# A change to a kernel

A Trainium2 kernel in raw Bass. Each change is traced through the code before it is run; then its result is given, and at the end why.

## The inputs

From the reference program:

~~~python
kernel_name = 'mk_gnn_ffn_d1_gnn_r8_481e9d'
~~~

The reference program's inputs, by name, type and shape:

~~~text
x: float32 [12500, 256]
src: int32 [200000]
dst: int32 [200000]
edge_weight: float32 [200000]
L0_gnn_W1: float32 [256, 256]
L0_gnn_b1: float32 [256]
L0_gnn_W2: float32 [256, 256]
L0_gnn_b2: float32 [256]
L0_ffn_W1: float32 [256, 1024]
L0_ffn_b1: float32 [1024]
L0_ffn_Wg: float32 [1024, 8]
L0_ffn_bg: float32 [8]
L0_ffn_Wd: float32 [8, 1024, 256]
L0_ffn_bd: float32 [8, 256]
~~~

## The kernel

This version passes the check below. Parts that the changes do not touch are left out, as marked.

~~~python
import concourse.bass as bass
from concourse import mybir
from contextlib import ExitStack
P = 128
def bass_gnn_then_routed_ffn(
    nc: bass.Bass,
    x: bass.AP,
    src: bass.AP,
    dst: bass.AP,
    edge_weight: bass.AP,
    gnn_W1: bass.AP,
    gnn_b1: bass.AP,
    gnn_W2: bass.AP,
    gnn_b2: bass.AP,
    ffn_W1: bass.AP,
    ffn_b1: bass.AP,
    ffn_Wg: bass.AP,
    ffn_bg: bass.AP,
    ffn_Wd: bass.AP,
    ffn_bd: bass.AP,
    out: bass.AP,
):
    f32, i32 = mybir.dt.float32, mybir.dt.int32
    ALU, ACT, AX = mybir.AluOpType, mybir.ActivationFunctionType, mybir.AxisListType
    N, C = x.shape
    E = dst.shape[0]
    HID = ffn_W1.shape[1]
    NX = ffn_Wg.shape[1]
    KC = C // P
    KH = HID // P
    T = 4
    GE = T * P
    W = 96
    SLOTS = 8
    HALF = SLOTS // 2
    ITERS = -(-E // (GE * SLOTS))
    NG = ITERS * SLOTS
    NH = NG // HALF
    NB = -(-N // P)
    LAST = N - (NB - 1) * P
    NPAD = NB * P
    DEPTH = 3
    AGG = NPAD + W
    GCH = -(-NG // P)
    TBL = NG + 8
    FULL_ROWS = E // GE
    LAST_EDGES = E - FULL_ROWS * GE
    BODY = (GCH - 1) * P
    TAILG = NG - BODY
    NT = NB + NX - 1
    REG = NPAD + NX * P
    QB = 4
    PAY = HID + C
    FAR = float(1 << 22)
    EPS = 1e-5
    KWIN = (N - 1) // W
    LNC = NB // T
    LNI = LNC // SLOTS
    LTAIL = NB - LNC * T
    assert NX * REG < (1 << 22) and NT * P <= REG and 0 < TAILG <= 32 and FULL_ROWS > BODY
    assert LNC == LNI * SLOTS and LTAIL == 2 and NT % QB == 1 and NB % 2 == 0 and NH < P
    xn_d = nc.dram_tensor("xn_scratch", [N, C], f32, kind="Internal").ap()
    h1_d = nc.dram_tensor("h1_scratch", [NPAD, C], f32, kind="Internal").ap()
    pay_d = nc.dram_tensor("pay_scratch", [NPAD, PAY], f32, kind="Internal").ap()
    list_d = nc.dram_tensor("list_scratch", [NX * REG, 2], i32, kind="Internal").ap()
    gtab_d = nc.dram_tensor("group_scratch", [2, GCH * P], i32, kind="Internal").ap()
    ctx = ExitStack()
    with ctx:
        def sb(name, shape, dt=f32):
            return ctx.enter_context(nc.sbuf_tensor(name, shape, dt))
        def ps(name, shape):
            return ctx.enter_context(nc.psum_tensor(name, shape, f32))
        def sem(name):
            return ctx.enter_context(nc.semaphore(name))
        aggT = sb("aggT", [P, KC, AGG])
# ... lines 76 to 80 left out
        S = sb("S", [P, 2, T, W])
# ... lines 82 to 87 left out
        w1 = sb("w1", [P, KC, HID])
        wgate = sb("wgate", [P, KH, NX])
        b1col = sb("b1col", [P, KH])
        brow = sb("brow", [1, 2 * C + NX])
        ident = sb("ident", [P, P])
        ones = sb("ones", [P, P])
        before = sb("before", [P, P])
# ... lines 95 to 100 left out
        zeros = sb("zeros", [P, KC, P])
# ... lines 102 to 105 left out
        HT = work[:, 0:HID].rearrange("p (k n) -> p k n", k=KH)
        hid = work[:, HID:2 * HID].rearrange("p (k n) -> p k n", k=KH)
        payh = work[:, 2 * HID:3 * HID]
        w0 = 3 * HID
        xnT = work[:, w0:w0 + C].rearrange("p (k n) -> p k n", k=KC)
        xn2, x1, xb = (work[:, w0 + C * n:w0 + C * (n + 1)] for n in (1, 2, 3))
        helu, hout = payh[:, 0:C], payh[:, C:2 * C]
        eneg = sb("eneg", [P, C])
        esum = sb("esum", [P, C])
        bstat = sb("bstat", [P, 6])
        bmv = sb("bmv", [P, 2])
        bstd = sb("bstd", [P, 2])
        LG = sb("LG", [P, NB + DEPTH, NX])
        epsc = sb("epsc", [P, 1])
# ... lines 120 to 129 left out
        RW = GCH * GE
        def table(n, dt=f32):
            v = flat[:, n * RW:(n + 1) * RW]
            return (v if dt is f32 else v.bitcast(dt)).rearrange("p (c e) -> p c e", c=GCH)
        rdst_i, rsrc_i, rwgt, rdst, rsrc, rrel = table(0, i32), table(1, i32), table(2), table(3), table(4), table(5)
        def gvec(n, dt=f32):
            v = flat[:, 6 * RW + n * GCH:6 * RW + (n + 1) * GCH]
            return v if dt is f32 else v.bitcast(dt)
        def grow(n, dt=f32):
            v = work[0:1, n * GCH * P:(n + 1) * GCH * P]
            return v if dt is f32 else v.bitcast(dt)
        rflat = rows[:, :, :, :].rearrange("p s t c -> p (s t c)")
        def gate(n):
            return rflat[:, n * NB * NX:(n + 1) * NB * NX].rearrange("p (b e) -> p b e", e=NX)
        def per_node(n):
            return rflat[:, 7 * NB * NX + n * NB:7 * NB * NX + (n + 1) * NB]
# ... lines 146 to 151 left out
        HTx = work[:, 0:2 * HID].rearrange("p (b k n) -> p b k n", b=2, k=KH)
        assert o2 + QB * C + QB * PAY <= KC * AGG and 6 * RW + 8 * GCH <= KC * AGG
        assert 8 * GCH * P <= 16 * C and 7 * NB * NX + 12 * NB <= SLOTS * T * C
        pA = ps("pA", [P, 2, 512])
        pZ = ps("pZ", [P, 512])
        pT = ps("pT", [P, 512])
        pB = ps("pB", [P, 1024])
        pC = ps("pC", [P, 1024])
        pOV = pZ[:, C:C + KC * W]
        pLG = pT[:, C:C + NX]
        block = ctx.enter_context(nc.Block())
        s_held = {e.engine: sem(f"held_{n}") for n, e in
                  (("sync", nc.sync), ("pool", nc.gpsimd), ("dve", nc.vector), ("act", nc.scalar))}
        s_const = sem("constants_ready")
        NCONST = 12
        s_rows_clear = sem("edge_rows_padded")
# ... lines 168 to 188 left out
        s_blkclear = sem("aggT_block_cleared")
# ... lines 190 to 197 left out
        s_ovc = [sem(f"overflow_window_moved_{l}") for l in range(2)]
        s_stage = [sem(f"block_staged_{l}") for l in range(2)]
        s_z = [sem(f"Z_ready_{l}") for l in range(2)]
        s_zexp = [sem(f"Z_exp_ready_{l}") for l in range(2)]
        s_zneg = [sem(f"Z_negative_part_{l}") for l in range(2)]
        s_elu = [sem(f"elu_ready_{l}") for l in range(2)]
        s_free = [sem(f"elu_store_done_{l}") for l in range(2)]
        s_eln = [sem(f"elu_step_{l}") for l in range(2)]
        s_h1st = sem("h1_stored")
        s_x1st = sem("x1_stored")
        s_xb = sem("x_block_loaded")
        s_tick = sem("dve_tick_step")
        s_var2 = sem("block_variance_ready")
        s_std2 = sem("block_std_ready")
        s_xn2 = sem("block_normalised")
        s_xT = sem("block_transposed")
        s_xTc = sem("block_transpose_copied")
        s_hT = sem("hidden_ready")
        s_hb = sem("hidden_biased")
        s_gelu = sem("hidden_activated")
        s_log = sem("logits_ready")
        s_lg = sem("logits_copied")
        s_hback = sem("hidden_transposed_back")
        s_payc = sem("hidden_rows_copied")
        s_payst = sem("hidden_rows_stored")
        s_payfree = sem("hidden_rows_store_done")
# ... lines 224 to 242 left out
        def need(eng, semaphore, value):
            if isinstance(value, int) and value < 1:
                return
            eng.wait_ge(semaphore, value)
        def hold(eng, semaphore, value):
            if isinstance(value, int) and value < 1:
                return
            eng.wait_ge(semaphore, value)
            if not isinstance(value, int):
                eng.sem_inc(s_held[eng.engine], 1)
        class Steps:
            def __init__(self, eng, semaphore):
                self.eng, self.sem, self.base, self.n = eng, semaphore, 0, 0
            def then(self, ins, own=False):
                self.n += 1
                ins.then_inc(self.sem, 1)
                (hold if own else need)(self.eng, self.sem, self.base + self.n)
        def within(value, low, high):
            return nc.s_assert_within(value, low, high, skip_runtime_bounds_check_because=
                                      "windows end at the group's largest dst, which is below the number of nodes")
        def runs(eng, count):
            yield 0
            with eng.Fori(1, count - 1) as i:
                yield i
            yield count - 1
        def ticks(eng, h, tick):
            g = HALF * h + HALF - 2
            start = eng.value_load(regs[0:1, bass.ds(g, 1), 3], min_val=0, max_val=NB)
            end = eng.value_load(regs[0:1, bass.ds(g + 1, 1), 3], min_val=0, max_val=NB)
            with eng.If(start < end):
                with eng.Fori(start, end) as j:
                    tick(nc.s_assert_within(j, 0, NB - 1, skip_runtime_bounds_check_because=
                                            "the table's last end is the number of blocks"))
        @block.sync
        def _(sp):
            def x_chunk(c):
                return x[bass.ds(c * (T * P), T * P), :].rearrange("(t p) f -> p t f", p=P)
            def xn_chunk(c):
                return xn_d[bass.ds(c * (T * P), T * P), :].rearrange("(t p) f -> p t f", p=P)
            AHEAD = SLOTS - 2
# ... lines 283 to 294 left out
            for i in runs(sp, LNI):
                for s in range(SLOTS):
                    c = SLOTS * i + s
                    to = (s + AHEAD) % SLOTS
                    if not isinstance(i, int) or c + AHEAD <= LNC:
                        need(sp, s_xst[to], 16 * (i + 1 if s >= 2 else i))
                        if isinstance(i, int) and c + AHEAD == LNC:
                            sp.dma_start(rows[:, to, 0, :], x[LNC * T * P:(NB - 1) * P, :]).then_inc(s_xin[to], 16)
                            sp.dma_start(rows[0:LAST, to, 1, :], x[(NB - 1) * P:N, :]).then_inc(s_xin[to], 16)
                        else:
                            sp.dma_start(rows[:, to, :, :], x_chunk(c + AHEAD)).then_inc(s_xin[to], 16)
# ... lines 306 to 311 left out
            sp.dma_start(xn_d[LNC * T * P:(NB - 1) * P, :], rows[:, 0, 0, :]).then_inc(s_xst[0], 16)
            sp.dma_start(xn_d[(NB - 1) * P:N, :], rows[0:LAST, 0, 1, :]).then_inc(s_xst[0], 16)
            for to, frm in ((wg1, gnn_W1), (wg2, gnn_W2), (w1, ffn_W1), (wgate, ffn_Wg)):
                sp.dma_start(to[:, :, :], frm.rearrange("(k p) n -> p k n", p=P)).then_inc(s_w, 16)
            for at, frm in ((0, gnn_b1), (C, gnn_b2), (2 * C, ffn_bg)):
                sp.dma_start(brow[0:1, at:at + frm.shape[0]], frm.rearrange("(a n) -> a n", a=1)).then_inc(s_w, 16)
            with nc.allow_non_contiguous_dma(reason="1024 bias values, once"):
                sp.dma_start(b1col[:, :], ffn_b1.rearrange("(k p) -> p k", p=P)).then_inc(s_w, 16)
            sp.wait_ge(s_const, NCONST)
            for e in range(NX):
                sp.dma_start(list_d[e * REG:(e + 1) * REG, :].rearrange("(p n) a -> p n a", p=P), fill[:, :, :])\
                  .then_inc(s_fill, 16)
            sp.sem_inc(s_free[0], 1)
            with sp.Fori(0, NB) as b:
                sp.wait_ge(s_elu[0], b + 2)
                sp.dma_start(h1_d[bass.ds(b * P, P), :], hout).then_inc(s_h1st, 16)
                sp.wait_ge(s_h1st, 16 * (b + 1))
                sp.sem_inc(s_free[0], 1)
            sp.sem_inc(s_free[1], 1)
            sp.sem_inc(s_payfree, 1)
            sp.wait_ge(s_elu[1], 1)
            sp.dma_start(xb, x[0:P, :]).then_inc(s_xb, 16)
            def hidden_rows(b):
                sp.wait_ge(s_payc, b + DEPTH + 2)
                sp.dma_start(pay_d[bass.ds(b * P, P), 0:HID], payh).then_inc(s_payst, 16)
                sp.wait_ge(s_payst, 16 * (b + 1))
                sp.sem_inc(s_payfree, 1)
            def x1_rows(b, nxt):
                sp.wait_ge(s_elu[1], b + 2)
                sp.dma_start(pay_d[bass.ds(b * P, P), HID:PAY], x1).then_inc(s_x1st, 16)
                if nxt:
                    nxt()
                sp.wait_ge(s_x1st, 16 * (b + 1))
                sp.sem_inc(s_free[1], 1)
            def load_x(b):
                sp.dma_start(xb, x[bass.ds(b * P, P), :]).then_inc(s_xb, 16)
            for b in range(DEPTH):
                x1_rows(b, lambda: load_x(b + 1))
                sp.wait_ge(s_payc, b + 2)
                sp.sem_inc(s_payfree, 1)
            with sp.Fori(DEPTH, NB - 2) as b:
                x1_rows(b, lambda: load_x(b + 1))
                hidden_rows(b - DEPTH)
            x1_rows(NB - 2, lambda: sp.dma_start(xb[0:LAST, :], x[(NB - 1) * P:N, :]).then_inc(s_xb, 16))
            hidden_rows(NB - 2 - DEPTH)
            x1_rows(NB - 1, None)
            for b in range(NB - 1 - DEPTH, NB):
                hidden_rows(b)
            sp.wait_ge(s_stage[1], NB + 1)
            for k in range(KH):
                sp.dma_start(wdk[:, k, :].rearrange("p (x c) -> p x c", x=NX),
                             ffn_Wd[:, k * P:(k + 1) * P, :].rearrange("x p c -> p x c")).then_inc(s_wd, 16)
            sp.dma_start(bd, ffn_bd.rearrange("x (a c) -> a (x c)", a=1)).then_inc(s_wd, 16)
            def load_ids(t, q):
                at = sp.value_load(etab[0:1, 1, bass.ds(t, 1)], min_val=0, max_val=NX * REG - P)
                sp.dma_start(ids[:, q, :], list_d[bass.ds(at, P), :]).then_inc(s_ids[q], 16)
# ... lines 368 to 382 left out
        def _(pool):
# ... lines 384 to 394 left out
            for to, pattern, base, per_lane in ((iota_w, [[1, W]], 0, 0), (woff, [[W, KWIN + 1]], 0, 0),
                                                (prefer, [[-1, NX]], NX, 0), (first, [[REG, NX]], 0, 0),
                                                (tnum, [[1, NT]], 0, 0), (node, [[P, NB]], 0, 1)):
                pool.iota(to[:, :], pattern, base=base, channel_multiplier=per_lane,
                          allow_small_or_imprecise_dtypes=True).then_inc(s_const, 1)
            pool.memset(fill[:, :, 0], N).then_inc(s_const, 1)
            pool.memset(fill[:, :, 1], 0).then_inc(s_const, 1)
            pool.memset(zeros[:, :, :], 0.0).then_inc(s_const, 1)
            pool.wait_ge(s_gvec, 1)
            with nc.allow_non_contiguous_dma(reason="512 values each, once"):
# ... lines 405 to 409 left out
            for i in runs(pool, LNI):
                for s in range(SLOTS):
                    c = SLOTS * i + s
                    hold(pool, s_nmr, c + 1)
                    pool.tensor_scalar(rows[:, s, T - 1, :], rows[:, s, T - 1, :], mv[:, s % 2, T - 1, 0:1],
                                       rstd[:, s % 2, T - 1:T], ALU.subtract, ALU.mult).then_inc(s_np, 1)
                if isinstance(i, int) and i == 0:
                    pool.wait_ge(s_tcopied, 3 * GCH)
                    pool.memset(aggT[:, 0, :], 0.0).then_inc(s_aggclear, 1)
                if isinstance(i, int) and i == LNI - 1:
                    pool.memset(aggT[:, 1, :], 0.0).then_inc(s_aggclear, 1)
            for layer, source in ((0, xn_d), (1, h1_d)):
                if layer == 0:
# ... lines 423 to 437 left out
            with pool.Fori(0, NB // 2) as i:
                for b2 in range(2):
                    hold(pool, s_place, 2 * i + b2 + 1)
                    pool.indirect_dma_start(list_d, bass.IndirectOffsetOnAxis(pstage[:, b2:b2 + 1], 0),
                                            nstage[:, b2, :], None,
                                            bounds_check=NX * REG - 1, oob_is_err=False).then_inc(s_list[b2], 16)
            pool.wait_ge(s_payst, 16 * NB)
            pool.wait_ge(s_x1st, 16 * NB)
            pool.wait_ge(s_stage[1], NB + 1)
            def gather(i, q):
                hold(pool, s_ids[q], 16 * (i + 1))
                pool.indirect_dma_start(payx[:, q, :], None, pay_d,
                                        bass.IndirectOffsetOnAxis(ids[:, q, 0:1], 0)).then_inc(s_pg[q], 16)
            def scatter(t, q):
                hold(pool, s_o, t + 3)
                pool.indirect_dma_start(out, bass.IndirectOffsetOnAxis(ids[:, q, 0:1], 0), obuf[:, q, :],
                                        None, bounds_check=N - 1, oob_is_err=False).then_inc(s_out[q], 16)
            LEAD = QB - 1
            for q in range(LEAD):
# ... lines 457 to 466 left out
        def _(act):
            for n in range(3 * GCH):
# ... lines 469 to 471 left out
                act.activation((tdst, tsrc, twgt)[n // GCH][:, :, c * P:c * P + cnt],
                               pB[:, (n % 2) * 512:(n % 2 + 1) * 512].rearrange("p (t g) -> p t g", t=T)[:, :, 0:cnt],
                               ACT.Copy).then_inc(s_tcopied, 1)
            def root(c, par, n):
                act.wait_ge(s_var, c + 1)
                act.activation(std[:, par, 0:n], mv[:, par, 0:n, 1], ACT.Sqrt, bias=epsc[:, :]).then_inc(s_std, 1)
            def normalise(c, slot, par, n):
                act.wait_ge(s_nmr, c + 1)
                for t in range(1, max(n - 1, 2)):
                    last = act.activation(rows[:, slot, t, :], rows[:, slot, t, :], ACT.Identity,
                                          bias=nmr[:, par, t:t + 1], scale=rstd[:, par, t:t + 1])
                last.then_inc(s_na, 1)
# ... lines 484 to 494 left out
            act.wait_ge(s_const, NCONST)
            def stage_block(layer, j, h):
                act.wait_ge(s_add[layer], HALF * (h + 1) + 2)
                hold(act, s_z[layer], j + 1)
                act.activation(stage[:, :, :], aggT[:, :, bass.ds(j * P, P)], ACT.Copy).then_inc(s_stage[layer], 1)
            def exponent(layer, j):
                act.wait_ge(s_z[layer], j + 2)
                act.wait_ge(s_elu[layer], j + 1)
                act.activation(zneg[:, :], pZ[:, 0:C], ACT.Relu, scale=-1.0).then_inc(s_zneg[layer], 1)
                act.wait_ge(s_zneg[layer], j + 1)
                act.activation(zexp[:, :], zneg[:, :], ACT.Exp, scale=-1.0).then_inc(s_zexp[layer], 1)
            def tick1(j, h):
                stage_block(0, j, h)
                hold(act, s_stage[0], j + 2)
                act.activation(aggT[:, :, bass.ds(j * P, P)], zeros[:, :, :], ACT.Copy).then_inc(s_blkclear, 1)
                exponent(0, j)
            def tick2(j, h, real=True):
                act.wait_ge(s_var2, j + 1)
                act.wait_ge(s_xn2, j + 1)
                act.activation(bstd[:, 0:1], bmv[:, 1:2], ACT.Sqrt, bias=epsc[:, :]).then_inc(s_std2, 1)
                if real:
                    stage_block(1, j, h)
                act.wait_ge(s_hb, j + 1)
                act.wait_ge(s_hback, j + 1)
                act.activation(HT, hid, ACT.Gelu).then_inc(s_gelu, 1)
                if real:
                    exponent(1, j)
                act.wait_ge(s_hback, j + 2)
                act.wait_ge(s_payfree, j + 1)
                act.activation(payh, pC[:, :], ACT.Copy).then_inc(s_payc, 1)
            for sm in (s_stage[0], s_zexp[0], s_stage[1], s_zexp[1], s_std2, s_gelu, s_payc):
                act.sem_inc(sm, 1)
            for layer in range(2):
                def stage_idx(g, s):
                    act.activation(idx[:, s, :], tsrc[:, :, bass.ds(g, 1)].rearrange("p t g -> p (t g)"),
                                   ACT.Copy).then_inc(s_idx[layer], 1)
                if layer:
                    for s in range(SLOTS):
# ... lines 533 to 535 left out
                for i in runs(act, ITERS):
                    for s in range(SLOTS):
                        if not isinstance(i, int) or i < ITERS - 1:
                            hold(act, s_gath[layer][s], 16 * T * (i + 1))
                            stage_idx(SLOTS * i + SLOTS + s, s)
                        if s % HALF == HALF - 1:
                            h = 2 * i + s // HALF
                            ticks(act, h, lambda j: (tick1, tick2)[layer](j, h))
            for j in range(NB, NB + DEPTH):
                tick2(j, None, real=False)
            act.wait_ge(s_dlog, 1)
            act.activation(gate(1), gate(0), ACT.Exp).then_inc(s_gexp, 1)
            def copy_half(t, b2):
                act.wait_ge(s_eT, t + 1)
                act.wait_ge(s_y, t + 1)
                act.activation(HTx[:, b2, 0:KH // 2, :],
                               (pB, pC)[b2][:, 0:512].rearrange("p (k n) -> p k n", k=KH // 2),
                               ACT.Copy).then_inc(s_eTa, 1)
            with act.Fori(0, NT // 2) as i:
                for b2 in range(2):
# ... lines 556 to 558 left out
        def _(dve):
# ... lines 560 to 567 left out
            LO, HI, D, Q = gvec(0), gvec(1), gvec(2), gvec(3)
# ... lines 569 to 587 left out
            def statistics(c, slot, par, n):
                for t in range(n):
                    last = v.bn_stats(stats[:, par, t, :], rows[:, slot, t, :])
                lnc.then(last, own=True)
                for t in range(n):
                    last = v.bn_aggr(mv[:, par, t, :], stats[:, par, t, :])
                last.then_inc(s_var, 1)
            def scales(c, slot, par, n):
                dve.wait_ge(s_std, c + 1)
                lnc.then(v.reciprocal(rstd[:, par, 0:n], std[:, par, 0:n]))
                v.scalar_tensor_tensor(out=nmr[:, par, 0:n], in0=mv[:, par, 0:n, 0], scalar=-1.0,
                                       in1=rstd[:, par, 0:n], op0=ALU.mult, op1=ALU.mult).then_inc(s_nmr, 1)
                v.tensor_scalar(rows[:, slot, 0, :], rows[:, slot, 0, :], mv[:, par, 0, 0:1], rstd[:, par, 0:1],
                                ALU.subtract, ALU.mult).then_inc(s_nd, 1)
            for i in runs(dve, LNI):
                first_chunk = isinstance(i, int) and i == 0
# ... lines 604 to 636 left out
            tc.then(v.tensor_copy(R[:, 0:NH], A[:, 1:NH + 1]))
            tc.then(v.tensor_scalar(R[:, 0:NH], R[:, 0:NH], 7, None, ALU.arith_shift_right))
            ends = regs[0:1, :, 3].rearrange("o (h g) -> o h g", g=HALF)
            tc.then(v.tensor_copy(ends[:, :, HALF - 1], R[:, 0:NH]))
            tc.then(v.tensor_copy(ends[:, 1:NH, HALF - 2], R[:, 0:NH - 1]))
            tc.then(v.memset(work[:, :], 0.0))
            v.memset(bmv[:, :], 1.0).then_inc(s_regs, 1)
            for sm in (s_xn2, s_hb, s_elu[0], s_elu[1], s_var2, s_xTc, s_lg):
                dve.sem_inc(sm, 1)
            dve.sem_inc(s_o, 2)
            dve.wait_ge(s_const, NCONST)
            dve.wait_ge(s_tcopied, 3 * GCH)
            dve.wait_ge(s_tbl_clear, 3)
            dve.wait_ge(s_regs, 1)
            dve.wait_ge(s_aggclear, 2)
            def build_S(layer, g, half):
                dve.wait_ge(s_mm[layer], g + (SLOTS - 1))
                for t in range(T):
                    last = v.tensor_scalar(S[:, half, t, :], iota_w[:, :], tdst[:, t, bass.ds(g, 1)],
                                           twgt[:, t, bass.ds(g, 1)], ALU.is_equal, ALU.mult)
                last.then_inc(s_S[layer], 1)
            def add_group(layer, g, half):
                ws = dve.value_load(regs[0:1, bass.ds(g, 1), 0], min_val=0, max_val=NG * P)
                we = dve.value_load(regs[0:1, bass.ds(g, 1), 1], min_val=0, max_val=NG * P)
                base = dve.value_load(regs[0:1, bass.ds(g, 1), 2], min_val=0, max_val=N - 1)
                hold(dve, s_add[layer], g + 2)
                with dve.If(ws < we):
                    with dve.Fori(ws, we) as w:
                        k = within(w - ws + 1, 1, KWIN)
                        v.tensor_scalar(cur[:, :], tdst[:, :, bass.ds(g, 1)].rearrange("p t g -> p (t g)"),
                                        woff[:, bass.ds(k, 1)], None, ALU.subtract).then_inc(s_ovc[layer], 1)
                        dve.wait_ge(s_ovc[layer], w + 1)
                        for t in range(T):
                            last = v.tensor_scalar(Sov[:, t, :], iota_w[:, :], cur[:, t:t + 1],
                                                   twgt[:, t, bass.ds(g, 1)], ALU.is_equal, ALU.mult)
                        last.then_inc(s_ovS[layer], 1)
                        dve.wait_ge(s_ovmm[layer], w + 1)
                        at = within(base + k * W, 0, N - 1)
                        far = aggT[:, :, bass.ds(at, W)]
                        v.tensor_tensor(far, far, pOV.rearrange("p (k n) -> p k n", k=KC), ALU.add)\
                         .then_inc(s_ovadd[layer], 1)
                        hold(dve, s_ovadd[layer], w + 1)
                dve.wait_ge(s_mm[layer], g + 1 + SLOTS)
                to = aggT[:, :, bass.ds(base, W)]
                v.tensor_tensor(to, to, pA[:, half, 0:KC * W].rearrange("p (k n) -> p k n", k=KC), ALU.add)\
                 .then_inc(s_add[layer], 1)
            def elu(layer, j, to):
                dve.wait_ge(s_zexp[layer], j + 2)
                v.tensor_scalar(eneg[:, :], zexp[:, :], -1.0, None, ALU.add).then_inc(s_eln[layer], 1)
                dve.wait_ge(s_free[layer], j + 1)
                dve.wait_ge(s_eln[layer], j + 1)
                return v.scalar_tensor_tensor(out=to, in0=pZ[:, 0:C], scalar=0.0, in1=eneg[:, :],
                                              op0=ALU.max, op1=ALU.add)
            def tick1(j):
                elu(0, j, hout).then_inc(s_elu[0], 1)
            bc = Steps(dve, s_tick)
            def tick2(j, real=True):
                bc.base, bc.n = 3 * j if real else 2 * NB + j, 0
                dve.wait_ge(s_std2, j + 2)
                bc.then(v.reciprocal(bstd[:, 1:2], bstd[:, 0:1]))
                dve.wait_ge(s_xT, j + 1)
                v.tensor_scalar(xn2, x1, bmv[:, 0:1], bstd[:, 1:2], ALU.subtract, ALU.mult).then_inc(s_xn2, 1)
                if real:
                    bc.then(elu(1, j, esum[:, :]))
                    dve.wait_ge(s_xb, 16 * (j + 1))
                    v.tensor_tensor(x1, esum[:, :], xb, ALU.add).then_inc(s_elu[1], 1)
                    dve.wait_ge(s_elu[1], j + 2)
                    bc.then(v.bn_stats(bstat[:, :], x1), own=True)
                    v.bn_aggr(bmv[:, :], bstat[:, :]).then_inc(s_var2, 1)
                dve.wait_ge(s_hT, j + 2)
                dve.wait_ge(s_gelu, j + 2)
                v.tensor_tensor(hid, pB[:, :].rearrange("p (k n) -> p k n", k=KH),
                                b1col[:, :].unsqueeze(2).to_broadcast([P, KH, P]), ALU.add).then_inc(s_hb, 1)
                dve.wait_ge(s_xT, j + 2)
                v.tensor_copy(xnT, pT[:, 0:C].rearrange("p (k n) -> p k n", k=KC)).then_inc(s_xTc, 1)
                dve.wait_ge(s_log, j + 2)
                v.tensor_copy(LG[:, bass.ds(j, 1), :].rearrange("p b e -> p (b e)"), pLG).then_inc(s_lg, 1)
            for layer in range(2):
                if layer:
                    dve.wait_ge(s_blkclear, NB)
                    dve.wait_ge(s_w, 8 * 16)
                dve.sem_inc(s_add[layer], 2)
                build_S(layer, 0, 0)
                with dve.Fori(0, ITERS) as i:
                    for s in range(SLOTS):
                        g = SLOTS * i + s
                        build_S(layer, g + 1, (s + 1) % 2)
                        add_group(layer, g, s % 2)
                        if s % HALF == HALF - 1:
                            ticks(dve, 2 * i + s // HALF, (tick1, tick2)[layer])
            for j in range(NB, NB + DEPTH):
                if j > NB:
                    dve.sem_inc(s_var2, 1)
                tick2(j, real=False)
            gc = Steps(dve, s_gate)
            dve.wait_ge(s_lg, NB + DEPTH + 1)
            dve.wait_ge(s_mm[1], NG + SLOTS)
            lg = LG[:, DEPTH:DEPTH + NB, :]
            DL, EX, SC, OH, CNT, INC, PL = (gate(n) for n in range(7))
            MX, EM, SM, RS, GATE, SMX, VAL, AT, FARV, PLACE = (per_node(n) for n in range(10))
            def wide(a):
                return a.unsqueeze(2).to_broadcast([P, NB, NX])
            def across(a):
                return a.unsqueeze(1).to_broadcast([P, NB, NX])
            gc.then(v.tensor_reduce(MX, lg, axis=AX.X, op=ALU.max))
            v.tensor_tensor(DL, lg, wide(MX), ALU.subtract).then_inc(s_dlog, 1)
            gc.then(v.tensor_scalar(VAL, node[:, :], float(N), None, ALU.is_lt))
            gc.then(v.tensor_scalar(FARV, VAL, -FAR, FAR, ALU.mult, ALU.add))
# ... lines 745 to 749 left out
            gc.then(v.tensor_tensor(SC, SC, wide(SMX), ALU.is_equal))
            v.tensor_tensor(OH, SC, wide(VAL), ALU.mult).then_inc(s_oh, 1)
            gc.then(v.tensor_reduce(SM, EX, axis=AX.X, op=ALU.add))
            gc.then(v.reciprocal(RS, SM))
            gc.then(v.tensor_tensor(GATE, EM, RS, ALU.mult))
            dve.wait_ge(s_rank, 1)
            HB = NB // 2
# ... lines 757 to 771 left out
            def stage_places(b, b2):
                v.tensor_copy(pstage[:, b2:b2 + 1], PLACE[:, bass.ds(b, 1)])
                v.tensor_copy(nstage[:, b2, 0:1], node[:, bass.ds(b, 1)])
                v.tensor_copy(nstage[:, b2, 1:2].bitcast(f32), GATE[:, bass.ds(b, 1)]).then_inc(s_place, 1)
# ... lines 776 to 805 left out
            def copy_half(t, b2):
                dve.wait_ge(s_eT, t + 1)
                v.tensor_copy(HTx[:, b2, KH // 2:KH, :],
                              (pB, pC)[b2][:, 512:1024].rearrange("p (k n) -> p k n", k=KH // 2)).then_inc(s_eTd, 1)
            def output(t, q, need_out):
                dve.wait_ge(s_y, t + 3)
                need_out()
                v.scalar_tensor_tensor(out=obuf[:, q, :], in0=pA[:, q % 2, 0:C], scalar=ids[:, q, 1:2].bitcast(f32),
                                       in1=payx[:, q, HID:PAY], op0=ALU.mult, op1=ALU.add).then_inc(s_o, 1)
            copy_half(0, 0)
            for q in range(QB):
                copy_half(q + 1, (q + 1) % 2)
                output(q, q, lambda: None)
            with dve.Fori(1, NT // QB) as i:
                for q in range(QB):
                    t = QB * i + q
                    copy_half(t + 1, (q + 1) % 2)
                    output(t, q, lambda: dve.wait_ge(s_out[q], 16 * i))
            output(NT - 1, 0, lambda: dve.wait_ge(s_out[0], 16 * (NT // QB)))
        @block.tensor
        def _(pe):
# ... lines 827 to 847 left out
            def products(slot, Sx, to, semaphore):
                for k in range(KC):
                    for t in range(T):
                        last = mm(to[:, k * W:(k + 1) * W], rows[:, slot, t, k * P:(k + 1) * P], Sx[:, t, :],
                                  start=(t == 0), stop=(t == T - 1))
                last.then_inc(semaphore, 1)
            def z_part(layer, j):
                wg, bat = ((wg1, 0), (wg2, C))[layer]
                pe.wait_ge(s_stage[layer], j + 2)
                pe.wait_ge(s_elu[layer], j + 1)
                mm(pZ[:, 0:C], ones[0:1, :], brow[0:1, bat:bat + C], start=True, stop=False)
                for k in range(KC):
                    last = mm(pZ[:, 0:C], stage[:, k, :], wg[:, k, :], start=False, stop=(k == KC - 1))
                last.then_inc(s_z[layer], 1)
            def tick1(j):
                z_part(0, j)
            def tick2(j, real=True):
                pe.wait_ge(s_xTc, j + 1)
                pe.wait_ge(s_hb, j + 1)
                for m in range(KH):
                    for k in range(KC):
                        last = mm(pB[:, m * P:(m + 1) * P], w1[:, k, m * P:(m + 1) * P], xnT[:, k, :],
                                  start=(k == 0), stop=(k == KC - 1))
                last.then_inc(s_hT, 1)
                pe.wait_ge(s_xn2, j + 2)
                for k in range(KC):
                    last = nc.tensor.transpose(pT[:, k * P:(k + 1) * P], xn2[:, k * P:(k + 1) * P], ident[:, :])
                last.then_inc(s_xT, 1)
                if real:
                    z_part(1, j)
                pe.wait_ge(s_gelu, j + 2)
                pe.wait_ge(s_xTc, j + 2)
                pe.wait_ge(s_lg, j + 1)
                mm(pLG, ones[0:1, :], brow[0:1, 2 * C:2 * C + NX], start=True, stop=False)
                for m in range(KH):
                    last = mm(pLG, HT[:, m, :], wgate[:, m, :], start=False, stop=(m == KH - 1))
                last.then_inc(s_log, 1)
                pe.wait_ge(s_payc, j + 1)
                for m in range(KH):
                    last = nc.tensor.transpose(pC[:, m * P:(m + 1) * P], HT[:, m, :], ident[:, :])
                last.then_inc(s_hback, 1)
            pe.wait_ge(s_w, 8 * 16)
            for layer in range(2):
                pe.sem_inc(s_mm[layer], SLOTS)
                with pe.Fori(0, ITERS) as i:
                    for s in range(SLOTS):
                        g = SLOTS * i + s
# ... lines 895 to 901 left out
                        pe.wait_ge(s_S[layer], g + 1)
                        pe.wait_ge(s_add[layer], g + 1)
                        products(s, S[:, s % 2, :, :], pA[:, s % 2, :], s_mm[layer])
                        if s % HALF == HALF - 1:
                            ticks(pe, 2 * i + s // HALF, (tick1, tick2)[layer])
            for j in range(NB, NB + DEPTH):
                tick2(j, real=False)
            pe.wait_ge(s_oh, 1)
            pe.wait_ge(s_payc, NB + DEPTH + 1)
            pe.wait_ge(s_hb, NB + DEPTH + 1)
            HB = NB // 2
            for to, what in ((pB, before), (pC, ones)):
                for n in range(2):
                    last = mm(to[:, n * 512:n * 512 + HB * NX], what[:, :],
                              gate(3)[:, n * HB:(n + 1) * HB, :].rearrange("p b e -> p (b e)"), start=True, stop=True)
            last.then_inc(s_rank, 1)
            pe.wait_ge(s_wd, 16 * (KH + 1))
            pe.wait_ge(s_etr, 1)
            def transpose_tile(i, q):
                pe.wait_ge(s_pg[q], 16 * (i + 1))
                for m in range(KH):
                    last = nc.tensor.transpose((pB, pC)[q % 2][:, m * P:(m + 1) * P],
                                               payx[:, q, m * P:(m + 1) * P], ident[:, :])
                last.then_inc(s_eT, 1)
            def expert(t, q):
                ec = pe.value_load(etab[0:1, 0, bass.ds(t, 1)], min_val=0, max_val=(NX - 1) * C)
                pe.wait_ge(s_o, t + 1)
                mm(pA[:, q % 2, 0:C], ones[0:1, :], bd[0:1, bass.ds(ec, C)], start=True, stop=False)
                pe.wait_ge(s_eTa, t + 1)
                pe.wait_ge(s_eTd, t + 1)
                for m in range(KH):
                    last = mm(pA[:, q % 2, 0:C], HTx[:, q % 2, m, :], wdk[:, m, bass.ds(ec, C)],
                              start=False, stop=(m == KH - 1))
                last.then_inc(s_y, 1)
# ... lines 936 to 941 left out
_INS = ['x', 'src', 'dst', 'edge_weight', 'L0_gnn_W1', 'L0_gnn_b1', 'L0_gnn_W2', 'L0_gnn_b2',
        'L0_ffn_W1', 'L0_ffn_b1', 'L0_ffn_Wg', 'L0_ffn_bg', 'L0_ffn_Wd', 'L0_ffn_bd']
def kernel(**inputs):
# ... lines 945 to 950 left out
    for name in _INS:
        a = _np.ascontiguousarray(inputs[name])
        arrays[f"in_{name}_dram"] = a
        args.append(nc.dram_tensor(f"in_{name}_dram", a.shape, _mybir.dt.from_np(a.dtype), kind="ExternalInput").ap())
    args.append(nc.dram_tensor("out_0_dram", inputs['x'].shape, _mybir.dt.float32, kind="ExternalOutput").ap())
# ... lines 956 to 960 left out
~~~

## The check

Each version is built for the chip and then run in the instruction-level simulator with its race detector on. The run must end, and the outputs must be finite and agree with the reference within bounds. A version can fail by a data race, a semaphore race, a deadlock, NaN or inf, wrong values, a read of memory that it has not written, or a refusal by the build. The simulator fills memory that was never written with NaN and refuses most reads of bytes that still belong to an earlier tile.

## Change 1, to the kernel above

~~~diff
--- before.py
+++ after.py
@@ -39,7 +39,7 @@
     NB = -(-N // P)
     LAST = N - (NB - 1) * P
     NPAD = NB * P
-    DEPTH = 3
+    DEPTH = 5
     AGG = NPAD + W
     GCH = -(-NG // P)
     TBL = NG + 8
@@ -158,7 +158,7 @@
         pB = ps("pB", [P, 1024])
         pC = ps("pC", [P, 1024])
         pOV = pZ[:, C:C + KC * W]
-        pLG = pT[:, C:C + NX]
+        pLG = pA[:, 1, KC * W:KC * W + NX]
         block = ctx.enter_context(nc.Block())
         s_held = {e.engine: sem(f"held_{n}") for n, e in
                   (("sync", nc.sync), ("pool", nc.gpsimd), ("dve", nc.vector), ("act", nc.scalar))}
@@ -203,6 +203,7 @@
         s_elu = [sem(f"elu_ready_{l}") for l in range(2)]
         s_free = [sem(f"elu_store_done_{l}") for l in range(2)]
         s_eln = [sem(f"elu_step_{l}") for l in range(2)]
+        s_zused = sem("Z_used_2")
         s_h1st = sem("h1_stored")
         s_x1st = sem("x1_stored")
         s_xb = sem("x_block_loaded")
@@ -265,6 +266,8 @@
             with eng.Fori(1, count - 1) as i:
                 yield i
             yield count - 1
+        def flows(k, j):
+            return not isinstance(j, int) or j - k < NB
         def ticks(eng, h, tick):
             g = HALF * h + HALF - 2
             start = eng.value_load(regs[0:1, bass.ds(g, 1), 3], min_val=0, max_val=NB)
@@ -322,8 +325,10 @@
                 sp.dma_start(list_d[e * REG:(e + 1) * REG, :].rearrange("(p n) a -> p n a", p=P), fill[:, :, :])\
                   .then_inc(s_fill, 16)
             sp.sem_inc(s_free[0], 1)
+            sp.wait_ge(s_elu[0], 2)
+            sp.sem_inc(s_free[0], 1)
             with sp.Fori(0, NB) as b:
-                sp.wait_ge(s_elu[0], b + 2)
+                sp.wait_ge(s_elu[0], b + 3)
                 sp.dma_start(h1_d[bass.ds(b * P, P), :], hout).then_inc(s_h1st, 16)
                 sp.wait_ge(s_h1st, 16 * (b + 1))
                 sp.sem_inc(s_free[0], 1)
@@ -331,32 +336,30 @@
             sp.sem_inc(s_payfree, 1)
             sp.wait_ge(s_elu[1], 1)
             sp.dma_start(xb, x[0:P, :]).then_inc(s_xb, 16)
-            def hidden_rows(b):
-                sp.wait_ge(s_payc, b + DEPTH + 2)
-                sp.dma_start(pay_d[bass.ds(b * P, P), 0:HID], payh).then_inc(s_payst, 16)
-                sp.wait_ge(s_payst, 16 * (b + 1))
+            def blocks_io(j, load=None, x1_rows=True, hidden_rows=True):
+                if x1_rows or load is not None:
+                    sp.wait_ge(s_elu[1], j + 2)
+                if load is not None:
+                    load()
+                if x1_rows:
+                    sp.dma_start(pay_d[bass.ds((j - 1) * P, P), HID:PAY], x1).then_inc(s_x1st, 16)
+                    sp.wait_ge(s_x1st, 16 * j)
+                sp.sem_inc(s_free[1], 1)
+                sp.wait_ge(s_payc, j + 2)
+                if hidden_rows:
+                    b = j - DEPTH
+                    sp.dma_start(pay_d[bass.ds(b * P, P), 0:HID], payh).then_inc(s_payst, 16)
+                    sp.wait_ge(s_payst, 16 * (b + 1))
                 sp.sem_inc(s_payfree, 1)
-            def x1_rows(b, nxt):
-                sp.wait_ge(s_elu[1], b + 2)
-                sp.dma_start(pay_d[bass.ds(b * P, P), HID:PAY], x1).then_inc(s_x1st, 16)
-                if nxt:
-                    nxt()
-                sp.wait_ge(s_x1st, 16 * (b + 1))
-                sp.sem_inc(s_free[1], 1)
-            def load_x(b):
-                sp.dma_start(xb, x[bass.ds(b * P, P), :]).then_inc(s_xb, 16)
-            for b in range(DEPTH):
-                x1_rows(b, lambda: load_x(b + 1))
-                sp.wait_ge(s_payc, b + 2)
-                sp.sem_inc(s_payfree, 1)
-            with sp.Fori(DEPTH, NB - 2) as b:
-                x1_rows(b, lambda: load_x(b + 1))
-                hidden_rows(b - DEPTH)
-            x1_rows(NB - 2, lambda: sp.dma_start(xb[0:LAST, :], x[(NB - 1) * P:N, :]).then_inc(s_xb, 16))
-            hidden_rows(NB - 2 - DEPTH)
-            x1_rows(NB - 1, None)
-            for b in range(NB - 1 - DEPTH, NB):
-                hidden_rows(b)
+            def load_x(j):
+                sp.dma_start(xb, x[bass.ds(j * P, P), :]).then_inc(s_xb, 16)
+            for j in range(DEPTH):
+                blocks_io(j, lambda: load_x(j), x1_rows=j > 0, hidden_rows=False)
+            with sp.Fori(DEPTH, NB - 1) as j:
+                blocks_io(j, lambda: load_x(j))
+            blocks_io(NB - 1, lambda: sp.dma_start(xb[0:LAST, :], x[(NB - 1) * P:N, :]).then_inc(s_xb, 16))
+            for j in range(NB, NB + DEPTH):
+                blocks_io(j, x1_rows=j == NB)
             sp.wait_ge(s_stage[1], NB + 1)
             for k in range(KH):
                 sp.dma_start(wdk[:, k, :].rearrange("p (x c) -> p x c", x=NX),
@@ -498,30 +501,34 @@
                 hold(act, s_z[layer], j + 1)
                 act.activation(stage[:, :, :], aggT[:, :, bass.ds(j * P, P)], ACT.Copy).then_inc(s_stage[layer], 1)
             def exponent(layer, j):
-                act.wait_ge(s_z[layer], j + 2)
+                act.wait_ge(s_z[layer], j + 1)
                 act.wait_ge(s_elu[layer], j + 1)
                 act.activation(zneg[:, :], pZ[:, 0:C], ACT.Relu, scale=-1.0).then_inc(s_zneg[layer], 1)
                 act.wait_ge(s_zneg[layer], j + 1)
                 act.activation(zexp[:, :], zneg[:, :], ACT.Exp, scale=-1.0).then_inc(s_zexp[layer], 1)
             def tick1(j, h):
-                stage_block(0, j, h)
-                hold(act, s_stage[0], j + 2)
-                act.activation(aggT[:, :, bass.ds(j * P, P)], zeros[:, :, :], ACT.Copy).then_inc(s_blkclear, 1)
+                if flows(0, j):
+                    stage_block(0, j, h)
                 exponent(0, j)
-            def tick2(j, h, real=True):
-                act.wait_ge(s_var2, j + 1)
-                act.wait_ge(s_xn2, j + 1)
-                act.activation(bstd[:, 0:1], bmv[:, 1:2], ACT.Sqrt, bias=epsc[:, :]).then_inc(s_std2, 1)
-                if real:
+                if flows(0, j):
+                    hold(act, s_stage[0], j + 2)
+                    act.activation(aggT[:, :, bass.ds(j * P, P)], zeros[:, :, :], ACT.Copy).then_inc(s_blkclear, 1)
+            def tick2(j, h):
+                if flows(0, j):
                     stage_block(1, j, h)
-                act.wait_ge(s_hb, j + 1)
-                act.wait_ge(s_hback, j + 1)
-                act.activation(HT, hid, ACT.Gelu).then_inc(s_gelu, 1)
-                if real:
+                if flows(1, j):
                     exponent(1, j)
+                if flows(2, j):
+                    act.wait_ge(s_var2, j + 1)
+                    act.wait_ge(s_xn2, j + 1)
+                    act.activation(bstd[:, 0:1], bmv[:, 1:2], ACT.Sqrt, bias=epsc[:, :]).then_inc(s_std2, 1)
                 act.wait_ge(s_hback, j + 2)
                 act.wait_ge(s_payfree, j + 1)
                 act.activation(payh, pC[:, :], ACT.Copy).then_inc(s_payc, 1)
+                if flows(4, j):
+                    act.wait_ge(s_hb, j + 2)
+                    act.wait_ge(s_log, j + 2)
+                    act.activation(HT, hid, ACT.Gelu).then_inc(s_gelu, 1)
             for sm in (s_stage[0], s_zexp[0], s_stage[1], s_zexp[1], s_std2, s_gelu, s_payc):
                 act.sem_inc(sm, 1)
             for layer in range(2):
@@ -541,8 +548,10 @@
                         if s % HALF == HALF - 1:
                             h = 2 * i + s // HALF
                             ticks(act, h, lambda j: (tick1, tick2)[layer](j, h))
+                if layer == 0:
+                    tick1(NB, None)
             for j in range(NB, NB + DEPTH):
-                tick2(j, None, real=False)
+                tick2(j, None)
             act.wait_ge(s_dlog, 1)
             act.activation(gate(1), gate(0), ACT.Exp).then_inc(s_gexp, 1)
             def copy_half(t, b2):
@@ -640,8 +649,10 @@
             tc.then(v.tensor_copy(ends[:, :, HALF - 1], R[:, 0:NH]))
             tc.then(v.tensor_copy(ends[:, 1:NH, HALF - 2], R[:, 0:NH - 1]))
             tc.then(v.memset(work[:, :], 0.0))
+            tc.then(v.memset(pZ[:, 0:C], 0.0))
+            tc.then(v.memset(pT[:, 0:C], 0.0))
             v.memset(bmv[:, :], 1.0).then_inc(s_regs, 1)
-            for sm in (s_xn2, s_hb, s_elu[0], s_elu[1], s_var2, s_xTc, s_lg):
+            for sm in (s_zused, s_xn2, s_hb, s_elu[0], s_elu[1], s_var2, s_xTc, s_lg):
                 dve.sem_inc(sm, 1)
             dve.sem_inc(s_o, 2)
             dve.wait_ge(s_const, NCONST)
@@ -683,32 +694,42 @@
             def elu(layer, j, to):
                 dve.wait_ge(s_zexp[layer], j + 2)
                 v.tensor_scalar(eneg[:, :], zexp[:, :], -1.0, None, ALU.add).then_inc(s_eln[layer], 1)
-                dve.wait_ge(s_free[layer], j + 1)
+                if layer == 0:
+                    dve.wait_ge(s_free[0], j + 1)
                 dve.wait_ge(s_eln[layer], j + 1)
                 return v.scalar_tensor_tensor(out=to, in0=pZ[:, 0:C], scalar=0.0, in1=eneg[:, :],
                                               op0=ALU.max, op1=ALU.add)
             def tick1(j):
                 elu(0, j, hout).then_inc(s_elu[0], 1)
             bc = Steps(dve, s_tick)
-            def tick2(j, real=True):
-                bc.base, bc.n = 3 * j if real else 2 * NB + j, 0
-                dve.wait_ge(s_std2, j + 2)
-                bc.then(v.reciprocal(bstd[:, 1:2], bstd[:, 0:1]))
-                dve.wait_ge(s_xT, j + 1)
-                v.tensor_scalar(xn2, x1, bmv[:, 0:1], bstd[:, 1:2], ALU.subtract, ALU.mult).then_inc(s_xn2, 1)
-                if real:
-                    bc.then(elu(1, j, esum[:, :]))
+            def tick2(j):
+                bc.base, bc.n = 2 * j, 0
+                if flows(3, j):
+                    dve.wait_ge(s_xT, j + 1)
+                    dve.wait_ge(s_hT, j + 1)
+                    v.tensor_copy(xnT, pT[:, 0:C].rearrange("p (k n) -> p k n", k=KC)).then_inc(s_xTc, 1)
+                if flows(4, j):
+                    dve.wait_ge(s_hT, j + 1)
+                    dve.wait_ge(s_gelu, j + 1)
+                    v.tensor_tensor(hid, pB[:, :].rearrange("p (k n) -> p k n", k=KH),
+                                    b1col[:, :].unsqueeze(2).to_broadcast([P, KH, P]), ALU.add).then_inc(s_hb, 1)
+                if flows(1, j):
+                    hsum = elu(1, j, esum[:, :])
+                    hsum.then_inc(s_zused, 1)
+                if flows(2, j):
+                    dve.wait_ge(s_std2, j + 2)
+                    bc.then(v.reciprocal(bstd[:, 1:2], bstd[:, 0:1]))
+                    dve.wait_ge(s_xT, j + 1)
+                    v.tensor_scalar(xn2, x1, bmv[:, 0:1], bstd[:, 1:2], ALU.subtract, ALU.mult).then_inc(s_xn2, 1)
+                if flows(1, j):
                     dve.wait_ge(s_xb, 16 * (j + 1))
+                    dve.wait_ge(s_free[1], j + 1)
+                    dve.wait_ge(s_zused, j + 2)
+                    dve.wait_ge(s_xn2, j + 2)
                     v.tensor_tensor(x1, esum[:, :], xb, ALU.add).then_inc(s_elu[1], 1)
                     dve.wait_ge(s_elu[1], j + 2)
                     bc.then(v.bn_stats(bstat[:, :], x1), own=True)
                     v.bn_aggr(bmv[:, :], bstat[:, :]).then_inc(s_var2, 1)
-                dve.wait_ge(s_hT, j + 2)
-                dve.wait_ge(s_gelu, j + 2)
-                v.tensor_tensor(hid, pB[:, :].rearrange("p (k n) -> p k n", k=KH),
-                                b1col[:, :].unsqueeze(2).to_broadcast([P, KH, P]), ALU.add).then_inc(s_hb, 1)
-                dve.wait_ge(s_xT, j + 2)
-                v.tensor_copy(xnT, pT[:, 0:C].rearrange("p (k n) -> p k n", k=KC)).then_inc(s_xTc, 1)
                 dve.wait_ge(s_log, j + 2)
                 v.tensor_copy(LG[:, bass.ds(j, 1), :].rearrange("p b e -> p (b e)"), pLG).then_inc(s_lg, 1)
             for layer in range(2):
@@ -724,10 +745,10 @@
                         add_group(layer, g, s % 2)
                         if s % HALF == HALF - 1:
                             ticks(dve, 2 * i + s // HALF, (tick1, tick2)[layer])
+                if layer == 0:
+                    tick1(NB)
             for j in range(NB, NB + DEPTH):
-                if j > NB:
-                    dve.sem_inc(s_var2, 1)
-                tick2(j, real=False)
+                tick2(j)
             gc = Steps(dve, s_gate)
             dve.wait_ge(s_lg, NB + DEPTH + 1)
             dve.wait_ge(s_mm[1], NG + SLOTS)
@@ -854,38 +875,41 @@
             def z_part(layer, j):
                 wg, bat = ((wg1, 0), (wg2, C))[layer]
                 pe.wait_ge(s_stage[layer], j + 2)
-                pe.wait_ge(s_elu[layer], j + 1)
+                pe.wait_ge((s_elu[0], s_zused)[layer], j + 2)
                 mm(pZ[:, 0:C], ones[0:1, :], brow[0:1, bat:bat + C], start=True, stop=False)
                 for k in range(KC):
                     last = mm(pZ[:, 0:C], stage[:, k, :], wg[:, k, :], start=False, stop=(k == KC - 1))
                 last.then_inc(s_z[layer], 1)
             def tick1(j):
                 z_part(0, j)
-            def tick2(j, real=True):
-                pe.wait_ge(s_xTc, j + 1)
-                pe.wait_ge(s_hb, j + 1)
+            def tick2(j):
+                if flows(4, j - 1):
+                    pe.wait_ge(s_gelu, j + 1)
+                pe.wait_ge(s_payc, j + 1)
                 for m in range(KH):
-                    for k in range(KC):
-                        last = mm(pB[:, m * P:(m + 1) * P], w1[:, k, m * P:(m + 1) * P], xnT[:, k, :],
-                                  start=(k == 0), stop=(k == KC - 1))
-                last.then_inc(s_hT, 1)
-                pe.wait_ge(s_xn2, j + 2)
-                for k in range(KC):
-                    last = nc.tensor.transpose(pT[:, k * P:(k + 1) * P], xn2[:, k * P:(k + 1) * P], ident[:, :])
-                last.then_inc(s_xT, 1)
-                if real:
-                    z_part(1, j)
-                pe.wait_ge(s_gelu, j + 2)
-                pe.wait_ge(s_xTc, j + 2)
+                    last = nc.tensor.transpose(pC[:, m * P:(m + 1) * P], HT[:, m, :], ident[:, :])
+                last.then_inc(s_hback, 1)
+                if flows(3, j):
+                    pe.wait_ge(s_xTc, j + 2)
                 pe.wait_ge(s_lg, j + 1)
                 mm(pLG, ones[0:1, :], brow[0:1, 2 * C:2 * C + NX], start=True, stop=False)
                 for m in range(KH):
                     last = mm(pLG, HT[:, m, :], wgate[:, m, :], start=False, stop=(m == KH - 1))
                 last.then_inc(s_log, 1)
-                pe.wait_ge(s_payc, j + 1)
-                for m in range(KH):
-                    last = nc.tensor.transpose(pC[:, m * P:(m + 1) * P], HT[:, m, :], ident[:, :])
-                last.then_inc(s_hback, 1)
+                if flows(3, j):
+                    pe.wait_ge(s_hb, j + 2)
+                    for m in range(KH):
+                        for k in range(KC):
+                            last = mm(pB[:, m * P:(m + 1) * P], w1[:, k, m * P:(m + 1) * P], xnT[:, k, :],
+                                      start=(k == 0), stop=(k == KC - 1))
+                    last.then_inc(s_hT, 1)
+                if flows(0, j):
+                    z_part(1, j)
+                if flows(2, j):
+                    pe.wait_ge(s_xn2, j + 2)
+                    for k in range(KC):
+                        last = nc.tensor.transpose(pT[:, k * P:(k + 1) * P], xn2[:, k * P:(k + 1) * P], ident[:, :])
+                    last.then_inc(s_xT, 1)
             pe.wait_ge(s_w, 8 * 16)
             for layer in range(2):
                 pe.sem_inc(s_mm[layer], SLOTS)
@@ -905,10 +929,10 @@
                         if s % HALF == HALF - 1:
                             ticks(pe, 2 * i + s // HALF, (tick1, tick2)[layer])
             for j in range(NB, NB + DEPTH):
-                tick2(j, real=False)
+                tick2(j)
             pe.wait_ge(s_oh, 1)
             pe.wait_ge(s_payc, NB + DEPTH + 1)
-            pe.wait_ge(s_hb, NB + DEPTH + 1)
+            pe.wait_ge(s_hb, NB + 5)
             HB = NB // 2
             for to, what in ((pB, before), (pC, ones)):
                 for n in range(2):
~~~

### Trace

**Step 1. Hunks in order.**
- DEPTH 3→5: LG columns and the tail ticks.
- `pLG` moves from pT to `pA[:, 1, KC*W:...]`, the bank of odd groups.
- New `s_zused`, new `flows`.
- SP: layer 0 store lagged by one; `blocks_io` replaces the row helpers (xb, x1, payh, s_free, s_payfree).
- ACT: `exponent` reads an older Z; tick order changed; an extra `tick1(NB)`.
- DVE: memsets of pZ and pT; `elu` without s_free[1]; tick2 reordered; `tick1(NB)`.
- PE: z_part waits, tick2 order, final s_hb value.

**Step 2. Constants.** `memset(aggT[:, 1` as the last chunk and pB of 1024 columns give KC=2, C=256, KH=8, HID=1024. pLG starts at column 192 of a 512-column bank, so it fits beside the products.

**Step 3. Starting values.** Does `act.wait_ge(s_z[layer], j + 1)` at j=0 deadlock, since z_part(0,0) now waits `s_elu[0]` ≥ 2? The printed ACT list does not prime s_z. The passing code waited j+2 = 2 at tick 0 after a single z_part, so s_z must start at 1 in PE lines left out. The same argument gives s_hT, s_xT, s_log and s_hback a start of 1. The wait at j=0 is met at once, and no cycle forms.

**Step 4. Layer 0.** Tick 0: ACT stages block 0, reads pZ, zexp=2; DVE writes a dummy hout, s_elu[0]=2; PE then writes Z0, s_z=2. SP sees 2 and raises s_free[0] to 2. Tick 1: ACT waits s_z≥2, DVE waits free≥2, writes block 0, s_elu=3, and SP's b=0 waits 3. Tick NB: s_z≥NB+1 is there (1+NB), s_elu reaches NB+2, which is b=NB-1's wait. Counts close. pZ at tick 0 holds `memset(pZ[:, 0:C], 0.0)`, and `tc.then` waits for it before s_elu[0] is raised.

**Step 5. Z held between ticks beside pOV.** pOV shares pZ's bank. Could ACT read Z while PE writes an overflow product? Within a tick, `stage_block` waits s_add for all groups of half h. A later overflow needs `s_ovS`, issued by DVE only after its tick, and that tick's elu waits zexp, hence ACT's pZ read. The PE overflow lines are left out, but the DVE side is a handshake per window. For `tick1(NB)` the last stage_block has waited, and layer 1's add_group follows DVE's `tick1(NB)`. No collision shown.

**Step 6. zexp across layers.** exponent(1,0) waits only the primed s_elu[1]. Could it overwrite zexp under elu(0,NB)? Its stage_block needs s_add[1] ≥ 6 or more, from DVE adds after `tick1(NB)`. Ordered.

**Step 7. pLG in pA bank 1.** After products(3) or products(7), PE enters its tick while DVE may still read `pA[:, 1]` in add_group. The logits wait `s_xTc` ≥ j+2, raised by DVE's tick-j copy, behind add_group in DVE's queue. The Trainium skill calls the VectorE queue strict FIFO, and the add is also an earlier instruction of that queue. Conversely, does an odd product run under DVE's LG copy? The group after a tick is s=4 or 0, bank 0; s=5 or 1 needs `s_S` from build_S in DVE's iteration s=4 or 0, after the tick. Two ticks in one half are parted by `s_lg` ≥ j+1. In ticks NB+3 and NB+4, without the xTc wait, no products remain. Flags: the logits group runs contiguously on PE with `start=True`; the products group was finished, so clearing its bits loses no sum.

**Step 8. Stages of layer 1.** Z at tick j is block j; x1 block j-1; xn2 and its transpose j-2; xnT and hT j-3; hid and gelu j-4; logits and hback j-5. LG column j is then block j-5, matching `LG[:, DEPTH:DEPTH+NB, :]`.
- xnT: waits s_xT, s_hT ≥ j+1 (tick j-1). PE rewrites pT after `s_xn2` ≥ j+2, later on DVE.
- hid: waits hT and gelu of j-1; PE rewrites pB after `s_hb` ≥ j+2.
- HT: gelu waits hback (via payc's wait) and `s_log` ≥ j+2; PE reads after gelu ≥ j+1.
- x1: waits esum (s_zused ≥ j+2), xn2's read (s_xn2 ≥ j+2), the store (s_free[1] ≥ j+1).
- bmv: ACT's std2 precedes xn2, which precedes the new bn_aggr.
- pC: transposes wait payc ≥ j+1; the copy waits hback ≥ j+2.

**Step 9. Within-tick cycles.** PE hback needs old values; logits need DVE xnT (old values); hT needs hid (old gelu); z needs stage and zused; xT needs xn2, which needs std2 and old var2. ACT gelu needs hid and logits. Every chain ends at tick j-1.

**Step 10. SP.** First load gives s_xb=16, consumed as dummy by tick 0. io(0) waits s_elu[1]≥2, reloads x(0), s_xb=32 for tick 1, x1 block 0. io(1) stores at row 0, waits 16. Middle: io(j) stores j-1, hidden row j-5. io(NB) stores NB-1, s_x1st=16·NB. io(NB+4) gives s_payst=16·NB. s_xb total 16(NB+1) meets tick NB. SP payc waits follow the elu ones; DVE's free needs io(j-1) only.

**Step 11. Tail counts.** s_xT 1+(NB+2)=NB+3, needed NB+3 at tick NB+2. s_hT ends NB+4, needed by hid at NB+3. s_var2 ends NB+2, needed at NB+1. s_hb ends 1+NB+4 = NB+5, PE's final wait. payc and lg end NB+6 = NB+DEPTH+1. `bc.base=2*j`: two steps per tick through NB, one at NB+1, base 2(NB+1). All reachable.

**Step 12. First reads.** pT is cleared, x1 and HT come from the work memset, bmv from its own. pB has no memset, and hid reads all 1024 columns at tick 0 before any hT. Who wrote them? The edge-table transposes, whose ACT copies DVE awaits through `s_tcopied`. Bank 0 takes n=0 (full chunk). Bank 1 takes n=1, a full chunk if GCH≥3; with GCH=2 it might hold only tail columns. The PE transpose lines are left out. NH < P and 8·GCH·P ≤ 16·C allow GCH up to 4. Nothing printed shows a hole; in LG the finite dummy result reaches column 1, below DEPTH.

**Step 13. Legality and space.** VectorE memset of fp32 PSUM is allowed; the LG copy reads PSUM once. LG grows 2·NX floats; one more semaphore. Whether left-out PE setup touches pT or pZ is unseen.

**Step 14. Weighing.** The riskiest access is pLG in bank 1 of pA, closed by `pe.wait_ge(s_xTc, j + 2)` one way and build_S's `s_S` the other. The residual doubt is pB's first read and the left-out setup. The forecast is a pass.

Verdict before the run: it passes the check (chance of passing: 82 in 100).

### Result

The version passed the check.

## Why change 1 passed

A near version failed with a data race:

~~~text
PsumBankConflict: PSUM bank conflict (core 0): DVE READ(pB) and the earlier PE WRITE(pB) both use PSUM bank 4, partitions 0-31, and nothing orders them: the earlier instruction is PE instruction #10433 and engine DVE is only synchronized with PE instructions through #10425.
Prior Instruction I-7189 :  PE Matmult out=[dt.float32@pB_set+384:[[1024, 128], [1, 128]]] in=[dt.float32@work_set+3200:[[4096, 128], [1, 128]], dt.float32@w1_set+1408:[[2048, 128], [1, 128]]] start_tensor_calc=False stop_tensor_calc=True tile_size=(128, 128) tile_position=(0, 0) 
[cut]
~~~

From that version to this one:

~~~diff
--- before.py
+++ after.py
@@ -710,4 +710,5 @@
                     v.tensor_copy(xnT, pT[:, 0:C].rearrange("p (k n) -> p k n", k=KC)).then_inc(s_xTc, 1)
                 if flows(4, j):
+                    dve.wait_ge(s_hT, j + 1)
                     dve.wait_ge(s_gelu, j + 1)
                     v.tensor_tensor(hid, pB[:, :].rearrange("p (k n) -> p k n", k=KH),
~~~

The easiest place to break is DVE's read of all of `pB` for `hid`. PE's first-layer products of tick j-1 must have landed. In most ticks `dve.wait_ge(s_hT, j + 1)` before the `xnT` copy covers this, and so does its repeat before `hid`.

The first stands under `flows(3, j)`, false at j = NB+3, while `flows(4, j)` is still true there. So in that one tick only the repeat orders the read after the products of tick NB+2.

The near version lacks exactly that repeat. The remaining `s_gelu` wait does not replace it: gelu of tick NB+2 waits `s_log`, and PE issues the logits before the `pB` products. The message matches. DVE is synchronized through PE #10425, which fits the last logits matmul, and the unordered write is #10433, eight later. `pB_set+384` with `w1_set+1408` (1024+384) is m=3, k=1, the eighth of sixteen products and the last into the first bank of `pB`. That NB+3 is the tick is inferred from the guards; the message prints no tick.

The rule is the message's: two engines on one PSUM bank and partitions need an order. The Trainium skill's PSUM page says the same per bank and quadrant, and calls the result a hardware error.

The trace in hindsight. The forecast was right. No step's conclusion is proved false. Step 6's "waits only the primed s_elu[1]" leaves out the wait on `s_z[1]` ≥ 1, which by step 3 is also met at once. Step 8 decided it: "hid: waits hT and gelu of j-1" names the wait whose absence broke the near version. Step 11 recounts correctly: s_hT ends at 1+(NB+3) = NB+4, which `hid` at NB+3 needs. Neither step noticed that at NB+3 this wait stands alone, without the `xnT` copy's wait. Step 14 put the greatest risk in `pLG`, whose closing is sound, but the near failure lay in `pB`. Step 3 inferred the starting semaphore values, and step 12 the first contents of `pB`; the lines that set both are left out. The pass shows no deadlock and no reported read of unwritten memory there in the simulator; no chip run is shown.

To carry over. When pipeline stages are guarded by separate end conditions, check each stage in the tick where the neighbouring stage has just switched off: a wait placed inside that neighbour's guard no longer protects it.
